# A change to a kernel

A Trainium2 kernel in raw Bass. Each change is traced through the code before it is run; then its result is given, and at the end why.

## The inputs

The reference program's inputs, by name, type and shape:

~~~text
L0_attn_a_X_embed: float32 [8, 512, 256]
L0_attn_a_Wq: float32 [256, 256]
L0_attn_a_bq: float32 [256]
L0_attn_a_Wk: float32 [256, 256]
L0_attn_a_bk: float32 [256]
L0_attn_a_Wv: float32 [256, 256]
L0_attn_a_bv: float32 [256]
L0_attn_a_Wo: float32 [256, 256]
L0_attn_a_bo: float32 [256]
L0_attn_b_W_qkv: float32 [256, 768]
L0_attn_b_b_qkv: float32 [768]
L0_attn_b_W_out: float32 [256, 256]
L0_attn_b_b_out: float32 [256]
L0_attn_b_rel_bias: float32 [513, 16]
L0_ffn_Wg: float32 [256, 8]
L0_ffn_Ws1: float32 [256, 512]
L0_ffn_Ws3: float32 [256, 512]
L0_ffn_Ws2: float32 [512, 256]
L0_ffn_We1: float32 [8, 256, 512]
L0_ffn_We3: float32 [8, 256, 512]
L0_ffn_We2: float32 [8, 512, 256]
~~~

## The kernel

This version passes the check below. Parts that the changes do not touch are left out, as marked.

~~~python
import concourse.bass as bass
from concourse import mybir
from contextlib import ExitStack
F32 = mybir.dt.float32
F32R = mybir.dt.float32r
ALU = mybir.AluOpType
ACT = mybir.ActivationFunctionType
AX = mybir.AxisListType
P = 128
D = 256
KD = D // P
HEADS = 16
DH = D // HEADS
T = 4096
TILES = T // P
EPS = 1e-5
def wait(eng, sem, value):
    if not isinstance(value, int) or value > 0:
        eng.wait_ge(sem, value)
def wait_apart(eng, sem, value):
    wait(eng, sem, value)
    if not isinstance(value, int):
        eng.nop(nofuse=True)
def build_attention_a(nc, x_in, Wq, bq, Wk, bk, Wv, bv, Wo, bo, x_out, v_d, rs_d, slot_rows, ext_sb, ext_d):
    HT = 4
    R = P // HT
    L = R * HEADS
    G = 4
    EXT_COPIES = P // TILES
    SCALE = 1.0 / D
    with ExitStack() as ctx:
        def sb(name, shape, dt=F32):
            return ctx.enter_context(nc.sbuf_tensor("aa_" + name, shape, dt))
        def pb(name):
            return ctx.enter_context(nc.psum_tensor("aa_" + name, [P, 512], F32))
# ... lines 36 to 39 left out
        ident = sb("ident", [P, P])
        ident_r = sb("ident_r", [P, P], F32R)
        w_qkv = sb("w_qkv", [P, KD, 3 * D])
        w_o = sb("w_o", [P, KD, D])
        b_qkv = sb("b_qkv", [P, 3 * D])
# ... lines 45 to 50 left out
        xn = sb("xn", [P, 2, D])
        xn_T = sb("xn_T", [P, 2, KD, P])
        qk = sb("qk", [P, 2, 2 * D])
        v_t = sb("v_t", [P, 2, D])
        parts = sb("parts", [P, 2, HEADS, 8, DH])
        qk_T = sb("qk_T", [P, 2, HT, HEADS, R], F32R)
        k_T = sb("k_T", [P, 2, HT, HEADS * R], F32R)
        neg_max = sb("neg_max", [P, 8])
        e_t = sb("e_t", [P, G, HT, L])
        den = sb("den", [P, G, HT])
        inv = sb("inv", [P, G, HT])
        rs_sb = sb("rs_sb", [P, L])
        rs_t = sb("rs_t", [P, 2, HEADS])
        v_p = sb("v_p", [P, 2, D])
        x_p = sb("x_p", [P, 2, D])
        xb = sb("xb", [P, 2, D])
# ... lines 67 to 74 stand in the diff
        blank_zeroed = sem("blank_zeroed")
        blank_ready = sem("blank_ready")
        blanks_filled = sem("blanks_filled")
        ext_stored = sem("ext_stored")
        w_loaded = sem("w_loaded")
        wq_scaled = sem("wq_scaled")
        ident_zeroed = sem("ident_zeroed")
        ident_ready = sem("ident_ready")
# ... lines 83 to 88 left out
        xn_T_ready = sem("xn_T_ready")
        qk_ps = sem("qk_ps")
        v_ps = sem("v_ps")
        qk_ready = sem("qk_ready")
        v_ready = sem("v_ready")
# ... lines 94 to 97 left out
        t_by_act = sem("t_by_act")
        t_by_dve = sem("t_by_dve")
# ... lines 100 to 103 left out
        exp_done = sem("exp_done")
# ... lines 105 to 114 left out
        y_ready = sem("y_ready")
        y_stored = [sem(f"y_stored{p}") for p in range(2)]
        block = ctx.enter_context(nc.Block())
        def run(eng, step):
            step(0, 0, 0)
            step(1, 1, 0)
            with eng.Fori(1, TILES // 2) as h:
                step(2 * h, 0, h)
                step(2 * h + 1, 1, h)
# ... lines 124 to 135 stand in the diff
            def load_x(j, p, h):
                tile = j % TILES if isinstance(j, int) else sp.snap(j % TILES, min_val=0, max_val=TILES - 1)
                wait(sp, xn_ready, j - 1)
                sp.dma_start(x_t[:, p, :], x_in[bass.ts(tile, P), :]).then_inc(x_loaded[p], 16)
            def store_v(j, p, h):
                wait(sp, v_ready, j + 1)
                sp.dma_start(v_d[bass.ts(j, P), :], v_t[:, p, :]).then_inc(v_stored[p], 16)
            def move_k(j, p, h):
                wait(sp, t_by_act, 2 * j + 2)
                wait(sp, t_by_dve, 2 * j + 2)
                wait(sp, s_done, 16 * (j - 1))
                sp.dma_start(k_T[0:64, p, :, :].bitcast(F32),
# ... lines 148 to 161 left out
            def store_y(j, p, h):
                wait(sp, y_ready, j + 1)
                sp.dma_start(x_out[bass.ts(j, P), :], y_t[:, p, :]).then_inc(y_stored[p], 16)
            for w, part in ((Wq, 0), (Wk, 1), (Wv, 2)):
                sp.dma_start(w_qkv[:, :, part * D:(part + 1) * D], w.rearrange("(k p) n -> p k n", p=P))\
                    .then_inc(w_loaded, 16)
            for b, part in ((bq, 0), (bk, 1), (bv, 2)):
                sp.dma_start(b_qkv[:, part * D:(part + 1) * D], b.partition_broadcast(P)).then_inc(w_loaded, 16)
            sp.dma_start(w_o[:], Wo.rearrange("(k p) n -> p k n", p=P)).then_inc(w_loaded, 16)
# ... lines 171 to 207 left out
        def _(pool):
# ... lines 209 to 212 left out
            nc.gpsimd.memset(ident[:], 0.0).then_inc(ident_zeroed, 1)
            pool.wait_ge(ident_zeroed, 1)
            nc.gpsimd.affine_select(out=ident[:], in_=ident[:], compare_op=ALU.not_equal, fill=1.0, base=0,
                                    pattern=[[-1, P]], channel_multiplier=1).then_inc(ident_ready, 1)
            pool.wait_ge(ident_ready, 1)
            nc.gpsimd.tensor_copy(ident_r[:], ident[:]).then_inc(ident_ready, 1)
            nc.gpsimd.memset(minus_half[:], -0.5).then_inc(ident_zeroed, 1)
            pool.wait_ge(ident_zeroed, 2)
            def normalise(j, p, h):
                wait_apart(pool, mv_done, j + 1)
                nc.gpsimd.tensor_scalar(rstd[:, p:p + 1], mean_var[:, p, 1:2], EPS, None, ALU.add)\
# ... lines 224 to 229 left out
                nc.gpsimd.tensor_scalar(xn[:, p, :], x_t[:, p, :], mean_var[:, p, 0:1], rstd[:, p:p + 1],
                                        ALU.subtract, ALU.mult).then_inc(xn_ready, 1)
            def split(j, p, h):
                wait(pool, qk_ready, j + 1)
                wait_apart(pool, t_ps, 4 * (j - 1))
                for m, hi, lo in ((0, slice(0, 2), slice(2, 4)), (1, slice(4, 8, 2), slice(5, 8, 2))):
                    src = qk[:, p, m * D:(m + 1) * D].rearrange("p (c x) -> p c x", x=DH).unsqueeze(1)\
# ... lines 237 to 240 left out
                for m, hi, lo in ((0, slice(0, 2), slice(2, 4)), (1, slice(4, 8, 2), slice(5, 8, 2))):
                    src = qk[:, p, m * D:(m + 1) * D].rearrange("p (c x) -> p c x", x=DH).unsqueeze(1)\
# ... lines 243 to 246 left out
            def weigh(j, p, h):
                wait(pool, post_loaded[p], 48 * (h + 1))
                wait(pool, y_ready, j - 1)
                nc.gpsimd.tensor_tensor(xb[:, p, :], x_p[:, p, :], b_o[:], ALU.add).then_inc(xb_ready, 1)
                wait(pool, ot_ps, j - 1)
                nc.gpsimd.tensor_tensor(o_t[:, p, :].rearrange("p (c x) -> p c x", x=DH),
# ... lines 253 to 259 left out
            normalise(2, 0, 1)
            split(1, 1, 0)
            def step(i, p, h):
                if has(i, 1):
                    weigh(i - 1, 1 - p, h - 1 + p)
                normalise(i + 3, 1 - p, h + 1 + p)
                split(i + 2, p, h + 1)
            run(pool, step)
# ... lines 268 to 281 stand in the diff
                wait(act, s_done, 16 * (j - 1))
                wait(act, k_T_moved[p], 16 * ((j - p) // 2) if isinstance(j, int) else k_moves(j, p))
                nc.scalar.activation(t_out(p, n), M[T_BANK[n]][:].rearrange("p (c e r) -> p c e r", c=4, e=HT), ACT.Copy)\
                    .then_inc(t_by_act, 1)
            def exp(i, p, g, e):
                n = 16 * i + 4 * g + e
                wait(act, max_done, n + 1)
# ... lines 289 to 295 stand in the diff
                wait(act, rs_stored, 16 * j)
                nc.scalar.activation(rs_sb[:].rearrange("p (r c) -> p r c", c=HEADS),
                                     RS[:].rearrange("p (c r) -> p r c", c=HEADS), ACT.Copy).then_inc(rs_copied, 1)
# ... lines 299 to 305 stand in the diff
            copy_xn_T(0, 0, 0)
            copy_xn_T(1, 1, 0)
            copy_t(0, 0, 0)
            copy_t(0, 0, 2)
            def step(i, p, h):
                for s in range(16):
                    exp(i, p, s // 4, s % 4)
                    if s == ACT_OT and has(i, 2):
                        copy_o_T(i - 2)
                    if s == ACT_RS and has(i, 1):
                        copy_rs(i - 1)
                    if s == ACT_XT:
                        copy_xn_T(i + 2, p, h + 1)
                    if s in ACT_T:
                        copy_t(i + 1, 1 - p, ACT_T[s])
# ... lines 321 to 325 left out
        def _(dve):
            def statistics(j, p):
                wait(dve, x_loaded[p], 16 * (j // 2 + 1) if isinstance(j, int) else 8 * (j - p) + 16)
                wait(dve, mv_done, j)
                nc.vector.bn_stats(stats[:], x_t[:, p, :]).then_inc(stats_done, 1)
                wait(dve, stats_done, j + 1)
                wait_apart(dve, xn_ready, j - 1)
                nc.vector.bn_aggr(mean_var[:, p, :], stats[:]).then_inc(mv_done, 1)
# ... lines 334 to 344 stand in the diff
                wait(dve, s_done, 16 * (j - 1))
                wait(dve, k_T_moved[p], 16 * (j // 2) if isinstance(j, int) else 8 * (j - p))
                nc.vector.tensor_copy(t_out(p, n), M[T_BANK[n]][:].rearrange("p (c e r) -> p c e r", c=4, e=HT))\
# ... lines 348 to 354 stand in the diff
                nc.vector.reciprocal(inv[:, gp, :], den[:, gp, :]).then_inc(inv_done, 1)
            def add_residual(j, p):
# ... lines 357 to 363 stand in the diff
            nc.vector.tensor_scalar(w_qkv[:, :, 0:D], w_qkv[:, :, 0:D], -SCALE, None, ALU.mult).then_inc(wq_scaled, 1)
            nc.vector.tensor_scalar(b_qkv[:, 0:D], b_qkv[:, 0:D], -SCALE, None, ALU.mult).then_inc(wq_scaled, 1)
            dve.wait_ge(wq_scaled, 2)
            statistics(0, 0)
            statistics(1, 1)
            add_qk(0, 0)
            add_v(0, 0)
            statistics(2, 0)
# ... lines 372 to 375 left out
            def step(i, p, h):
                for s in range(16):
# ... lines 378 to 380 left out
                    if s == DVE_Y and has(i, 2):
# ... lines 382 to 384 left out
                    if s == DVE_STATS:
                        statistics(i + 3, 1 - p)
                    if s == DVE_QK:
                        add_qk(i + 2, p)
                    if s == DVE_V:
                        add_v(i + 2, p)
            run(dve, step)
            invert(4 * TILES - 1, 3)
            add_residual(TILES - 2, 0)
            add_residual(TILES - 1, 1)
        @block.tensor
# ... lines 396 to 433 stand in the diff
                                               .bitcast(F32R), ident_r[:])
# ... lines 435 to 442 stand in the diff
                if g == 0:
                    wait(pe, rs_copied, i)
                for e in range(4):
                    last = nc.tensor.matmul(RS[e * R:(e + 1) * R, :], inv[:, g, e:e + 1].broadcast_to([P, R]),
                                            e_t[:, g, e, :], start=g == 0, stop=g == 3)
# ... lines 448 to 463 stand in the diff
            pe.wait_ge(wq_scaled, 2)
            pe.wait_ge(k_T_padded, 1)
            transpose_x(0, 0)
            transpose_x(1, 1)
            for j in range(2):
                for k in range(KD):
                    project_qk(j, j, k)
# ... lines 471 to 473 left out
            def step(i, p, h):
                for s in range(16):
# ... lines 476 to 481 left out
                    if s == PE_OT and has(i, 2):
                        transpose_o(i - 2, p)
                    if s == PE_WO and has(i, 2):
                        output(i - 2, p)
                    if s == PE_XT:
                        transpose_x(i + 2, p)
                    if s in PE_T:
                        transpose_parts(i + 1, 1 - p, PE_T[s])
                    if s in PE_QK:
                        project_qk(i + 2, p, PE_QK.index(s))
                    if s == PE_V:
# ... lines 493 to 503 left out
SEQ = 512
IB = SEQ // P
EXT = SEQ + P - 1 + SEQ - P
TOEP = 2 * SEQ - P
def build_bias_rows(nc, rel_bias, ext_sb):
    NR = 2 * MAX_REL + 1
    LO = EXT // 2 - MAX_REL
    with ExitStack() as ctx:
        def sb(name, shape):
            return ctx.enter_context(nc.sbuf_tensor("rb_" + name, shape, F32))
        def sem(name):
            return ctx.enter_context(nc.semaphore("rb_" + name))
# ... lines 516 to 559 left out
def build_attention_b(nc, x_in, W_qkv, b_qkv_d, W_out, b_out, x_out, ext_d):
    N = TILES
    with ExitStack() as ctx:
        def sb(name, shape, dt=F32):
            return ctx.enter_context(nc.sbuf_tensor("ab_" + name, shape, dt))
        def pb(name):
            return ctx.enter_context(nc.psum_tensor("ab_" + name, [P, 512], F32))
# ... lines 567 to 570 left out
        VW = 32
        ident_r = sb("ident_r", [P, P], F32R)
        ident = ident_r[:].bitcast(F32)
        w_qkv = sb("w_qkv", [P, KD, 3 * D])
        w_o = sb("w_o", [P, KD, D])
        b_qkv = sb("b_qkv", [P, 3 * D])
# ... lines 577 to 583 left out
        xn = sb("xn", [P, 2, D])
        xn_T = sb("xn_T", [P, 2, KD, P])
        qk = sb("qk", [P, 2 * D])
# ... lines 587 to 589 left out
        k_T = sb("k_T", [P, 2, HEADS // 2, SEQ], F32R)
        v_t = sb("v_t", [P, 2, IB, HEADS, VW])
        neg_max = sb("neg_max", [P, 8])
        e_t = sb("e_t", [P, 8, SEQ])
# ... lines 594 to 596 left out
        o_t = sb("o_t", [P, 2, D])
        o_T = sb("o_T", [P, KD, P])
        x_p = sb("x_p", [P, 2, D])
        y_t = sb("y_t", [P, 2, D])
        S = [pb(f"s{i}") for i in range(3)]
        ET = [pb(f"et{i}") for i in range(2)]
        O = pb("o")
        M = [pb(f"m{i}") for i in range(2)]
# ... lines 605 to 618 left out
        xn_T_ready = sem("xn_T_ready")
        qk_ps = sem("qk_ps")
        v_ps = sem("v_ps")
        qk_ready = sem("qk_ready")
        v_ready = sem("v_ready")
# ... lines 624 to 626 left out
        t_by_act = sem("t_by_act")
        t_by_dve = sem("t_by_dve")
# ... lines 629 to 632 left out
        exp_done = sem("exp_done")
# ... lines 634 to 645 left out
        y_ready = sem("y_ready")
# ... lines 647 to 656 left out
        def has(i, back):
            return not isinstance(i, int) or i >= back
        LAG = 5
        PE_QK, PE_OUT, PE_XT, PE_WO, PE_OT, PE_V = 1, 3, 5, 6, 8, 10
        PE_T = {10: 0, 12: 1, 13: 2, 15: 3}
        PE_PV, ACT_O = 11, 12
        ACT_OUT, ACT_XT = 2, 3
        ACT_T = {9: 0, 12: 2, 14: 3}
        DVE_STATS, DVE_QK, DVE_Y, DVE_O, DVE_V, DVE_T1 = 1, 3, 7, 8, 10, 13
        def group_of(s, first):
            return (s - first) // 4 if (s - first) % 4 == 0 else None
        def in_prologue(j):
            return isinstance(j, int) and j < AHEAD
        def qk_of(j):
            return e_T[:, 0, 0, :, :].rearrange("p c t -> p (c t)") if in_prologue(j) and j % 2 else qk[:]
        def parts_of(j):
            lent = e_t[:, 0:4, :].rearrange("p (m a) (b x) -> p m (a b x)", m=2, x=DH)\
# ... lines 674 to 687 left out
        def _(sp):
            def load_x(j, k):
                tile = j % N if isinstance(j, int) else sp.snap(j % N, min_val=0, max_val=N - 1)
                wait(sp, xn_ready, j - 1)
                sp.dma_start(x_t[:, k % 2, :], x_in[bass.ts(tile, P), :]).then_inc(x_loaded[k % 2], 16)
            def move_q(j, k):
                wait_apart(sp, t_by_act, 3 * j + 1)
                wait_apart(sp, t_by_dve, j + 1)
# ... lines 696 to 700 left out
            def load_xp(i, k):
                wait(sp, y_ready, i - 1)
                sp.dma_start(x_p[:, k % 2, :], x_in[bass.ts(i, P), :]).then_inc(xp_loaded[k % 2], 16)
            def store_y(j, k):
                wait(sp, y_ready, j + 1)
                sp.dma_start(x_out[bass.ts(j, P), :], y_t[:, k % 2, :]).then_inc(y_stored[k % 2], 16)
            sp.dma_start(w_qkv[:], W_qkv.rearrange("(k p) n -> p k n", p=P)).then_inc(w_loaded, 16)
            sp.dma_start(b_qkv[:], b_qkv_d.partition_broadcast(P)).then_inc(w_loaded, 16)
            sp.dma_start(w_o[:], W_out.rearrange("(k p) n -> p k n", p=P)).then_inc(w_loaded, 16)
# ... lines 710 to 719 left out
            def step(i, k):
                if not isinstance(i, int) or i + 1 < N:
# ... lines 722 to 735 left out
        def _(pool):
            unity = o_t[:, 0, 0:P]
            nc.gpsimd.memset(unity, 0.0).then_inc(ident_zeroed, 1)
            nc.gpsimd.memset(minus_half[:], -0.5).then_inc(ident_zeroed, 1)
            nc.gpsimd.memset(v_t[:], 0.0).then_inc(v_cleared, 1)
# ... lines 741 to 746 left out
            nc.gpsimd.memset(v_t[:].rearrange("p b i h w -> p (b i h) w")[:, :, DH:DH + 1], 1.0).then_inc(v_ones, 1)
            def normalise(j, k):
                p = k % 2
                wait_apart(pool, mv_done, j + 1)
                nc.gpsimd.tensor_scalar(rstd[:, p:p + 1], mean_var[:, p, 1:2], EPS, None, ALU.add)\
# ... lines 752 to 757 left out
                nc.gpsimd.tensor_scalar(xn[:, p, :], x_t[:, p, :], mean_var[:, p, 0:1], rstd[:, p:p + 1],
                                        ALU.subtract, ALU.mult).then_inc(xn_ready, 1)
            def split(j):
                wait(pool, qk_ready, j + 1)
# ... lines 762 to 770 left out
            def add_bias(i, k):
                wait(pool, xp_loaded[k % 2], own(i, k))
                nc.gpsimd.tensor_tensor(x_p[:, k % 2, :], x_p[:, k % 2, :], b_o[:], ALU.add).then_inc(xb_ready, 1)
# ... lines 774 to 787 left out
        def t_out(n, k):
            at, pairs = k % IB * P, slice(n % 2 * 4, n % 2 * 4 + 4)
            return q_T[:, pairs, at:at + P] if n < 2 else k_T[:, k // IB % 2, pairs, at:at + P]
        def t_out_free(j, k, n):
            return 16 * (j - IB) + 1 if n < 2 else 16 * (j - k % IB - IB)
        T_BANK = [0, 1, 0, 1]
        OT = M[0]
        OUT_T, WO = [M[1][:, 0:D]] * 2
        def XT(j):
            return (S[0] if in_prologue(j) else M[0])[:, 0:D]
        def QK(j):
            return (S[1] if in_prologue(j) else M[0])[:]
        def V(j):
            return (S[2] if in_prologue(j) else M[1])[:, 0:D]
# ... lines 802 to 804 left out
        def _(act):
            def copy_xn_T(j, k):
                wait(act, xt_ps, j + 1)
                wait(act, v_ps, j - 1)
                nc.scalar.activation(xn_T[:, k % 2, :, :], XT(j).rearrange("p (k t) -> p k t", k=KD), ACT.Copy)\
                    .then_inc(xn_T_ready, 1)
            def copy_t(j, k, n):
                wait(act, t_ps, 4 * j + n + 1)
                wait(act, s_done, t_out_free(j, k, n))
                nc.scalar.activation(t_out(n, k), psum_heads(M[T_BANK[n]][:]), ACT.Copy).then_inc(t_by_act, 1)
            def exp(i, s):
                wait(act, max_done, 16 * i + s + 1)
                q = s % 8
                nc.scalar.activation(e_t[:, q, :], e_t[:, q, :], ACT.Exp, bias=neg_max[:, q:q + 1], scale=-1.0)\
                    .then_inc(exp_done, 1)
            def copy_et(i, s):
# ... lines 821 to 824 left out
                nc.scalar.activation(e_T[:, g % 2, s % 4, :, :], psum_heads(ET[0][:]), ACT.Copy).then_inc(et_by_act, 1)
            def copy_o(i, g, k):
# ... lines 827 to 829 left out
                nc.scalar.activation(o_sb[:, (k + g // 4) % 2, g % 4, :], O[:, 0:P], ACT.Copy).then_inc(o_copied, 1)
            def copy_o_T(j):
                wait(act, oT_ps, j + 1)
                wait(act, wo_ps, j)
                nc.scalar.activation(o_T[:], OUT_T.rearrange("p (k t) -> p k t", k=KD), ACT.Copy)\
# ... lines 835 to 842 left out
            def step(i, k):
                for s in range(16):
# ... lines 845 to 852 left out
                    if s == ACT_XT:
                        copy_xn_T(i + AHEAD + 1, k + AHEAD + 1)
                    if s in ACT_T:
                        copy_t(i + AHEAD, k + AHEAD, ACT_T[s])
# ... lines 857 to 864 left out
        def _(dve):
# ... lines 866 to 872 left out
            def add_qk(j):
                wait(dve, qk_ps, j + 1)
                wait(dve, parts_ready, 2 * (j - 1) if in_prologue(j) else 2 * j)
                nc.vector.tensor_tensor(qk_of(j), QK(j), b_qkv[:, 0:2 * D], ALU.add).then_inc(qk_ready, 1)
            def add_v(j, k):
                wait(dve, v_ps, j + 1)
                wait(dve, pv_done, 4 * (j - k % IB - IB))
                nc.vector.tensor_tensor(v_t[:, k // IB % 2, k % IB, :, 0:DH],
                                        V(j).rearrange("p (h x) -> p h x", x=DH),
                                        b_qkv[:, 2 * D:3 * D].rearrange("p (h x) -> p h x", x=DH), ALU.add)\
                    .then_inc(v_ready, 1)
            def copy_t(j, k, n):
                wait(dve, t_ps, 4 * j + n + 1)
                wait(dve, s_done, t_out_free(j, k, n))
                nc.vector.tensor_copy(t_out(n, k), psum_heads(M[T_BANK[n]][:])).then_inc(t_by_dve, 1)
            def add_bias(i, k, s):
# ... lines 889 to 892 left out
                nc.vector.tensor_tensor_reduce(out=e_t[:, s % 8, :], in0=S[(k * 16 + s) % 3][:],
                                               in1=toep[:, s, at:at + SEQ], scale=1.0, scalar=3.0e38, op0=ALU.add,
                                               op1=ALU.min, accum_out=neg_max[:, s % 8:s % 8 + 1])\
# ... lines 896 to 902 left out
            def divide(j, k):
                groups = OT[:].rearrange("p (h w) -> p h w", w=VW)
# ... lines 905 to 909 left out
                nc.vector.tensor_tensor(o_t[:, k % 2, :].rearrange("p (h x) -> p h x", x=DH), groups[:, :, 0:DH],
                                        rec[:].unsqueeze(2).broadcast_to([P, HEADS, DH]), ALU.mult)\
                    .then_inc(norm_done, 1)
            def add_residual(j, k):
# ... lines 914 to 916 left out
                nc.vector.tensor_tensor(y_t[:, k % 2, :], WO, x_p[:, k % 2, :], ALU.add)\
                    .then_inc(y_ready, 1)
# ... lines 919 to 921 left out
            nc.vector.tensor_scalar(w_qkv[:, :, 0:D], w_qkv[:, :, 0:D], -1.0 / DH ** 0.5, None, ALU.mult)\
                .then_inc(wq_scaled, 1)
            nc.vector.tensor_scalar(b_qkv[:, 0:D], b_qkv[:, 0:D], -1.0 / DH ** 0.5, None, ALU.mult)\
# ... lines 925 to 939 left out
            def step(i, k):
                for s in range(16):
                    if isinstance(i, int) and i == 0 and s % 4 == 0:
# ... lines 943 to 950 left out
                    if s == DVE_QK:
                        add_qk(i + AHEAD)
                    if s == DVE_V:
                        add_v(i + AHEAD, k + AHEAD)
                    if s == DVE_Y and has(i, 3):
                        add_residual(i - 3, k + BODY - 3)
                    if s == DVE_STATS:
# ... lines 958 to 966 left out
        def _(pe):
            def transpose_x(j, k):
                wait(pe, xn_ready, j + 1)
                if in_prologue(j):
                    wait(pe, xn_T_ready, j)
                elif isinstance(j, int) and j == AHEAD:
                    wait(pe, t_by_act, 3 * j - 1)
                else:
                    wait(pe, qk_ready, j)
                for c in range(KD):
                    last = nc.tensor.transpose(XT(j)[:, c * P:(c + 1) * P], xn[:, k % 2, c * P:(c + 1) * P], ident[:])
                last.then_inc(xt_ps, 1)
            def project_qk(j, k):
                wait(pe, xn_T_ready, j + 1)
                if in_prologue(j):
                    wait(pe, qk_ready, j)
                else:
                    wait(pe, t_by_act, 3 * j - 1)
                for c in range(KD):
                    last = nc.tensor.matmul(QK(j), xn_T[:, k % 2, c, :], w_qkv[:, c, 0:2 * D],
                                            start=c == 0, stop=c == KD - 1)
                last.then_inc(qk_ps, 1)
            def project_v(j, k):
                if in_prologue(j):
                    wait(pe, v_ready, j)
                else:
                    wait(pe, t_by_act, 3 * j)
                wait(pe, y_ready, j - AHEAD - 2)
                for c in range(KD):
                    last = nc.tensor.matmul(V(j), xn_T[:, k % 2, c, :], w_qkv[:, c, 2 * D:3 * D],
                                            start=c == 0, stop=c == KD - 1)
                last.then_inc(v_ps, 1)
            def transpose_parts(j, n):
                wait(pe, parts_ready, 2 * (j + 1))
                if in_prologue(j) and n < 2:
                    wait(pe, t_by_act, 3 * j - 1 + n)
                elif n == 0:
                    wait(pe, qk_ready, j + 1)
                    if not isinstance(j, int) or j >= AHEAD:
                        wait(pe, xn_T_ready, j + 2)
                    wait(pe, norm_done, j - AHEAD - 1)
                elif n == 1:
                    wait(pe, v_ready, j + 1)
                elif n == 2:
                    wait(pe, t_by_act, 3 * j + 1)
                else:
                    wait(pe, t_by_dve, j + 1)
                kind, unit = (F32, ident) if in_prologue(j) and j % 2 else (F32R, ident_r[:])
                for c in range(4):
                    m = n % 2 * 4 + c
                    last = nc.tensor.transpose(M[T_BANK[n]][:, c * P:(c + 1) * P].bitcast(kind),
# ... lines 1018 to 1020 left out
            def scores(i, k, s):
                n = 16 * i + s
                wait(pe, max_done, n - 1 if k == 0 and s < 2 else n - 2)
                if s == 0 and k % IB == 0:
                    wait(pe, t_by_act, 3 * (i + IB))
                    wait(pe, t_by_dve, i + IB)
                if s == 0:
                    wait(pe, q_moved[k % 2], 32 * (i // 2 + 1) if isinstance(i, int) else 16 * (i - k % 2) + 32)
                nc.tensor.matmul(S[(k * 16 + s) % 3][:], q_apart[:, k % 2, s, :],
                                 k_T[:, k // IB % 2, s // 2, :], start=True, stop=True).then_inc(s_done, 1)
            def transpose_e(i, s):
                n = 16 * i + s
                wait(pe, exp_done, n + 1)
                wait(pe, et_by_dve if s % 2 else et_by_act, 8 * i + s // 2)
                for c in range(IB):
                    last = nc.tensor.transpose(ET[s % 2][:, c * P:(c + 1) * P], e_t[:, s % 8, c * P:(c + 1) * P],
                                               ident[:])
                last.then_inc(et_ps, 1)
            def values(group, gk):
# ... lines 1040 to 1043 left out
                for c in range(IB):
                    for q in range(4):
                        last = nc.tensor.matmul(O[q * VW:(q + 1) * VW, 0:P], v_t[:, b, c, gk % 4 * 4 + q, :],
                                                e_T[:, gk % 2, q, c, :], start=c == 0, stop=c == IB - 1)
                last.then_inc(pv_done, 1)
            def transpose_o(j, k):
                wait(pe, o_copied, 4 * (j + 1))
                for g in range(HEADS // 4):
                    last = nc.tensor.transpose(OT[:, g * P:(g + 1) * P], o_sb[:, k % 2, g, :], ident[:])
                last.then_inc(ot_ps, 1)
            def transpose_out(j, k):
                wait(pe, norm_done, j + 1)
                for c in range(KD):
                    last = nc.tensor.transpose(OUT_T[:, c * P:(c + 1) * P], o_t[:, k % 2, c * P:(c + 1) * P],
                                               ident[:])
                last.then_inc(oT_ps, 1)
            def output(j):
                wait(pe, o_T_ready, j + 1)
                for c in range(KD):
                    last = nc.tensor.matmul(WO, o_T[:, c, :], w_o[:, c, :], start=c == 0, stop=c == KD - 1)
# ... lines 1064 to 1075 left out
            pe.wait_ge(xn_T_ready, AHEAD)
            pe.wait_ge(qk_ready, AHEAD)
            pe.wait_ge(v_ready, AHEAD)
            def step(i, k):
                m = i + AHEAD
                for s in range(16):
                    scores(i, k, s)
                    if s == PE_QK:
                        project_qk(m, k + AHEAD)
                    if s == PE_OUT and has(i, 3):
                        wait(pe, t_by_act, 3 * m)
                        transpose_out(i - 3, k + BODY - 3)
                    if s == PE_WO and has(i, 3):
                        output(i - 3)
                    if s == PE_OT and has(i, 2):
                        wait(pe, xn_T_ready, m + 2)
                        transpose_o(i - 2, k)
                    if s == PE_V:
                        project_v(m, k + AHEAD)
                    if s in PE_T:
                        transpose_parts(m, PE_T[s])
                    if s == PE_XT:
# ... lines 1098 to 1108 left out
            wait(pe, t_by_act, 3 * (N + AHEAD))
# ... lines 1110 to 1112 left out
            for j in range(N - 3, N):
                transpose_out(j, j)
                output(j)
                wait(pe, y_ready, j + 1)
# ... lines 1117 to 1126 left out
GT = 4
GROUPS = TILES // GT
ROW = D + 2
def build_ffn(nc, tag, x_in, Wg, Ws1, Ws3, Ws2, We1, We3, We2, x_out, rows_d):
    with ExitStack() as ctx:
        def sb(name, shape, dt=F32):
            return ctx.enter_context(nc.sbuf_tensor(tag + name, shape, dt))
        def sem(name):
            return ctx.enter_context(nc.semaphore(tag + name))
        ident = sb("ident", [P, P])
# ... lines 1137 to 1148 left out
        with ExitStack() as c1:
            def sb1(name, shape, dt=F32):
                return c1.enter_context(nc.sbuf_tensor(tag + name, shape, dt))
            def sem1(name):
                return c1.enter_context(nc.semaphore(tag + name))
# ... lines 1154 to 1161 left out
            xn = sb1("xn", [P, 2, GT, D])
            xn_T = sb1("xn_T", [P, 2, GT, KD, P])
            XT = [c1.enter_context(nc.psum_tensor(tag + f"xt{i}", [P, 512], F32)) for i in range(4)]
# ... lines 1165 to 1175 left out
            xn_T_ready = sem1("xn_T_ready")
# ... lines 1177 to 1202 left out
            def _(pool):
                nc.gpsimd.memset(ident[:], 0.0).then_inc(consts_ready, 1)
                nc.gpsimd.memset(minus_half[:], -0.5).then_inc(consts_ready, 1)
                pool.wait_ge(consts_ready, 2)
                nc.gpsimd.affine_select(out=ident[:], in_=ident[:], compare_op=ALU.not_equal, fill=1.0, base=0,
                                        pattern=[[-1, P]], channel_multiplier=1).then_inc(consts_ready, 1)
                def step(g, p):
                    wait_apart(pool, mv_done, GT * g + GT)
                    nc.gpsimd.tensor_scalar(rstd[:, p, :], mean_var[:, p, :, 1], EPS, None, ALU.add)\
# ... lines 1212 to 1221 left out
            def _(dve):
# ... lines 1223 to 1231 left out
                def normalise(g, r):
# ... lines 1233 to 1237 left out
                    for i in range(GT):
                        last = nc.vector.tensor_scalar(xn[:, p, i, :], x_t[:, r, i, :], mean_var[:, p, i, 0:1],
# ... lines 1240 to 1262 left out
            def _(act):
                def step(g, p, start=False):
# ... lines 1265 to 1267 left out
                    for q in range(2):
                        wait(act, xt_ps, 2 * g + q + 1)
                        wait(act, gl_ps, g - 1)
                        nc.scalar.activation(xn_T[:, p, 2 * q:2 * q + 2, :, :],
                                             XT[2 * p + q][:].rearrange("p (a k t) -> p a k t", a=2, k=KD), ACT.Copy)\
                            .then_inc(xn_T_ready, 1)
                    if not start:
                        copy_gl(g - 1, 1 - p)
                def copy_gl(g, p):
                    wait(act, gl_ps, g + 1)
                    wait(act, lt_ps, g - 1)
                    nc.scalar.activation(gl_sb[:, p, :], GL[p][0:E, :], ACT.Copy).then_inc(gl_copied, 1)
# ... lines 1280 to 1285 left out
                for whole, parts in ((s_up_whole, s_up), (s_down_whole, s_down)):
                    nc.scalar.activation(parts[0][:], whole[:], ACT.Copy).then_inc(s_high_ready, 1)
# ... lines 1288 to 1291 left out
            def _(pe):
                def transpose_xn(g, p):
                    wait(pe, xn_ready, g + 1)
                    for q in range(2):
                        wait(pe, xn_T_ready, 2 * g + q - 3)
# ... lines 1297 to 1301 left out
                def gate_logits(g, p):
                    wait(pe, xn_T_ready, 2 * g + 2)
# ... lines 1304 to 1334 left out
        with ExitStack() as c2:
            def sb2(name, shape, dt=F32):
                return c2.enter_context(nc.sbuf_tensor(tag + name, shape, dt))
            def sem2(name):
                return c2.enter_context(nc.semaphore(tag + name))
            def pb2(name):
                return c2.enter_context(nc.psum_tensor(tag + name, [P, 512], F32))
# ... lines 1342 to 1374 left out
            y_t = sb2("y_t", [P, 2, D])
            A = [pb2(f"a{i}") for i in range(2)]
            B = [pb2(f"b{i}") for i in range(2)]
            X = pb2("x")
# ... lines 1379 to 1401 left out
            y_ready = sem2("y_ready")
# ... lines 1403 to 1412 left out
            def _(sp):
# ... lines 1414 to 1416 left out
                def store_sum(t, p):
                    wait(sp, y_ready, t + 1)
                    sp.dma_start(x_out[bass.ts(t, P), :], x_r[:, p, :]).then_inc(x_r_stored[p], 16)
                def load_x(t, r):
# ... lines 1421 to 1426 left out
                    if not fixed:
                        wait_apart(sp, y_ready, passed)
# ... lines 1429 to 1451 left out
            def _(pool):
# ... lines 1453 to 1494 left out
                def add_y(t, r):
# ... lines 1496 to 1498 left out
                    wait(pool, y_ready, t + 1)
# ... lines 1500 to 1554 left out
            def _(dve):
# ... lines 1556 to 1581 left out
                nc.vector.tensor_tensor(mask[:], hot[:, 0, :, :], hot[:, 1, :, :], ALU.add).then_inc(mask_ready, 1)
# ... lines 1583 to 1634 left out
                def weigh_y(t, r):
                    wait(dve, y_ps, t + 1)
                    wait(dve, added, 16 * (t - TILES - 1))
                    nc.vector.tensor_scalar(y_t[:, r % 2, :], Y[r % 2][:, 0:D], x_t[:, r, 0, D + 1:ROW], None, ALU.mult)\
                        .then_inc(y_ready, 1)
                def add_residual(t, r):
# ... lines 1641 to 1643 left out
                    nc.vector.scalar_tensor_tensor(x_r[:, p, :], Y[p][:, 0:D], 1.0 / (1 + TOP), x_r[:, p, :],
                                                   ALU.mult, ALU.add).then_inc(y_ready, 1)
# ... lines 1646 to 1681 left out
            def _(pe):
# ... lines 1683 to 1718 left out
                def down(t, p, e):
                    wait(pe, hid_T_ready, t + 1)
                    wait(pe, y_ready, t - 1)
# ... lines 1722 to 1776 left out
def build_network(nc, x, a_w, b_w, f_w, out):
# ... lines 1778 to 1785 left out
    W_qkv, b_qkv, W_out, b_out, rel_bias = b_w
# ... lines 1787 to 1812 left out
~~~

## The check

Each version is built for the chip and then run in the instruction-level simulator with its race detector on. The run must end, and the outputs must be finite and agree with the reference within bounds. A version can fail by a data race, a semaphore race, a deadlock, NaN or inf, wrong values, a read of memory that it has not written, or a refusal by the build. The simulator fills memory that was never written with NaN and refuses most reads of bytes that still belong to an earlier tile. The race detector takes semaphore waits and drains, with what follows from them, as order. Queue order serves between TensorE's matmuls and transposes, except in the row-tile case below; on another engine it does not order a compute instruction's write after an earlier compute instruction's read, whatever the distance. It also counts as data races, when nothing orders them, two engines on one PSUM bank and 32-partition quadrant, reads included; two matmuls from different row tiles of one tiling mode into one bank and quadrant; and two Pool instructions in which different Q7 cores both read or both write the same 16 partitions, the cores being counted from each operand's start partition. A wait on an engine's compute instruction covers its earlier compute instructions. Most reads of SBUF or PSUM bytes last written under another tensor's name are refused, padding included.

## Change 1, to the kernel above

~~~diff
--- before.py
+++ after.py
@@ -67,8 +67,8 @@
         o_t = sb("o_t", [P, 2, D])
         o_T = sb("o_T", [P, KD, P])
         y_t = sb("y_t", [P, 2, D])
-        S = [pb(f"s{i}") for i in range(4)]
-        M = [pb(f"m{i}") for i in range(3)]
+        S = [pb(f"s{i}") for i in range(5)]
+        M = [pb(f"m{i}") for i in range(2)]
         RS = pb("rs")
         blank = sb("blank", [P, D + 2])
         blank_no = sb("blank_no", [P, 1], mybir.dt.int32)
@@ -124,12 +124,12 @@
         def has(i, back):
             return not isinstance(i, int) or i >= back
         PE_R = {1: -2, 5: -1, 9: 0, 13: 1}
-        PE_OT, PE_WO, PE_XT, PE_QK, PE_V = 0, 3, 5, (11, 13), 14
-        PE_T = {6: 0, 7: 1, 9: 2, 10: 3}
-        ACT_OT, ACT_RS, ACT_XT = 0, 3, 4
-        ACT_T = {5: 0, 8: 2}
+        PE_OT, PE_WO, PE_XT, PE_QK, PE_V = 2, 4, 6, (12, 13), 14
+        PE_T = {7: 0, 8: 1, 10: 2, 11: 3}
+        ACT_OT, ACT_RS, ACT_XT = 1, 3, 5
+        ACT_T = {6: 0, 9: 2}
         DVE_INV = {3: -1, 7: 0, 11: 1, 15: 2}
-        DVE_Y, DVE_STATS, DVE_QK, DVE_V = 4, 9, 13, 15
+        DVE_Y, DVE_STATS, DVE_QK, DVE_V = 5, 10, 13, 14
         DVE_T = {8: 1, 11: 3}
         @block.sync
         def _(sp):
@@ -268,14 +268,18 @@
             weigh(TILES - 1, 1, TILES // 2 - 1)
         def t_out(p, n):
             return qk_T[:, p, :, 4 * n:4 * n + 4, :].rearrange("p e c r -> p c e r")
-        T_BANK = [0, 2, 0, 1]
-        XT_BANK, QK_BANK, V_BANK, OT_BANK, WO_BANK = 1, 2, 0, 1, 1
+        T_BANK = [1, 0, 1, 0]
+        XT, OT, V = M[0][:, 0:D], M[0][:, 0:D], M[0][:, D:2 * D]
+        QK, WO = M[1][:], M[1][:, 0:D]
+        S_BANK = [0, 1, 2, 3, 0, 4, 1, 2, 0, 3, 4, 1, 0, 2, 3, 4]
+        def since(s):
+            return next(d for d in range(1, 17) if S_BANK[(s - d) % 16] == S_BANK[s])
         @block.scalar
         def _(act):
             def copy_xn_T(j, p, h):
                 wait(act, xt_ps, j + 1)
                 wait(act, v_ps, j - 1)
-                nc.scalar.activation(xn_T[:, p, :, :], M[XT_BANK][:, 0:D].rearrange("p (k t) -> p k t", k=KD),
+                nc.scalar.activation(xn_T[:, p, :, :], XT.rearrange("p (k t) -> p k t", k=KD),
                                      ACT.Copy).then_inc(xn_T_ready, 1)
             def copy_t(j, p, n):
                 wait(act, t_ps, 4 * j + n + 1)
@@ -289,7 +293,7 @@
                 if e == 0:
                     wait(act, rs_done, 4 * (i - 1) + g + 1)
                 shift = neg_max[:, 4 * (g % 2) + e:4 * (g % 2) + e + 1]
-                nc.scalar.activation(e_t[:, g, e, :], S[e][:], ACT.Exp, bias=shift,
+                nc.scalar.activation(e_t[:, g, e, :], S[S_BANK[4 * g + e]][:], ACT.Exp, bias=shift,
                                      scale=-1.0, accum_out=den[:, g, e:e + 1]).then_inc(exp_done, 1)
             def copy_rs(j):
                 wait(act, rs_done, 4 * (j + 1))
@@ -299,7 +303,7 @@
             def copy_o_T(j):
                 wait(act, ot_ps, j + 1)
                 wait(act, wo_ps, j)
-                nc.scalar.activation(o_T[:], M[OT_BANK][:, 0:D].rearrange("p (k t) -> p k t", k=KD), ACT.Copy)\
+                nc.scalar.activation(o_T[:], OT.rearrange("p (k t) -> p k t", k=KD), ACT.Copy)\
                     .then_inc(o_T_ready, 1)
             def k_moves(j, p):
                 return 8 * (j - p)
@@ -334,11 +338,11 @@
             def add_qk(j, p):
                 wait(dve, qk_ps, j + 1)
                 wait(dve, parts_ready, 2 * (j - 1))
-                nc.vector.tensor_tensor(qk[:, p, :], M[QK_BANK][:], b_qkv[:, 0:2 * D], ALU.add).then_inc(qk_ready, 1)
+                nc.vector.tensor_tensor(qk[:, p, :], QK, b_qkv[:, 0:2 * D], ALU.add).then_inc(qk_ready, 1)
             def add_v(j, p):
                 wait(dve, v_ps, j + 1)
                 wait(dve, v_stored[p], 16 * (j // 2) if isinstance(j, int) else 8 * (j - p))
-                nc.vector.tensor_tensor(v_t[:, p, :], M[V_BANK][:, 0:D], b_qkv[:, 2 * D:3 * D], ALU.add)\
+                nc.vector.tensor_tensor(v_t[:, p, :], V, b_qkv[:, 2 * D:3 * D], ALU.add)\
                     .then_inc(v_ready, 1)
             def copy_t(j, p, n):
                 wait(dve, t_ps, 4 * j + n + 1)
@@ -348,7 +352,7 @@
                     .then_inc(t_by_dve, 1)
             def maximum(i, g, e):
                 wait(dve, s_done, 16 * i + 4 * g + e + 1)
-                nc.vector.tensor_reduce(neg_max[:, 4 * (g % 2) + e:4 * (g % 2) + e + 1], S[e][:], AX.X, ALU.min)\
+                nc.vector.tensor_reduce(neg_max[:, 4 * (g % 2) + e:4 * (g % 2) + e + 1], S[S_BANK[4 * g + e]][:], AX.X, ALU.min)\
                     .then_inc(max_done, 1)
             def invert(group, gp):
                 wait(dve, exp_done, 4 * (group + 1))
@@ -357,7 +361,7 @@
                 wait(dve, wo_ps, j + 1)
                 wait(dve, xb_ready, j + 1)
                 wait(dve, y_stored[p], 16 * (j // 2) if isinstance(j, int) else 8 * (j - p))
-                nc.vector.tensor_tensor(y_t[:, p, :], M[WO_BANK][:, 0:D], xb[:, p, :], ALU.add).then_inc(y_ready, 1)
+                nc.vector.tensor_tensor(y_t[:, p, :], WO, xb[:, p, :], ALU.add).then_inc(y_ready, 1)
             nc.vector.memset(k_T[64:P, :, :, :].rearrange("p b e c -> p (b e c)").bitcast(F32), 0.0)\
                 .then_inc(k_T_padded, 1)
             dve.wait_ge(w_loaded, 8 * 16)
@@ -396,38 +400,44 @@
         def _(pe):
             def transpose_x(j, p):
                 wait(pe, xn_ready, j + 1)
-                wait(pe, y_ready, j - 3)
+                if not isinstance(j, int) or j >= 2:
+                    wait(pe, t_by_dve, 2 * (j - 1))
+                    wait(pe, v_ready, j)
                 wait(pe, xn_T_ready, j)
                 for k in range(KD):
-                    last = nc.tensor.transpose(M[XT_BANK][:, k * P:(k + 1) * P], xn[:, p, k * P:(k + 1) * P], ident[:])
+                    last = nc.tensor.transpose(XT[:, k * P:(k + 1) * P], xn[:, p, k * P:(k + 1) * P], ident[:])
                 last.then_inc(xt_ps, 1)
             def project_qk(j, p, k):
                 if k == 0:
                     wait(pe, xn_T_ready, j + 1)
-                    wait(pe, t_by_dve, 2 * (j - 1) + 1 if not isinstance(j, int) or j >= 2 else 0)
+                    wait(pe, t_by_act, 2 * j if not isinstance(j, int) or j >= 2 else 0)
                     wait(pe, qk_ready, j)
-                product = nc.tensor.matmul(M[QK_BANK][:], xn_T[:, p, k, :], w_qkv[:, k, 0:2 * D],
+                product = nc.tensor.matmul(QK, xn_T[:, p, k, :], w_qkv[:, k, 0:2 * D],
                                            start=k == 0, stop=k == KD - 1)
                 if k == KD - 1:
                     product.then_inc(qk_ps, 1)
             def project_v(j, p):
-                wait(pe, t_by_act, 2 * j if not isinstance(j, int) or j >= 2 else 0)
+                wait(pe, t_by_dve, 2 * j if not isinstance(j, int) or j >= 2 else 0)
                 wait(pe, v_ready, j)
+                if isinstance(j, int) and j < 2:
+                    wait(pe, xn_T_ready, 2)
                 for k in range(KD):
-                    last = nc.tensor.matmul(M[V_BANK][:, 0:D], xn_T[:, p, k, :], w_qkv[:, k, 2 * D:3 * D],
+                    last = nc.tensor.matmul(V, xn_T[:, p, k, :], w_qkv[:, k, 2 * D:3 * D],
                                             start=k == 0, stop=k == KD - 1)
                 last.then_inc(v_ps, 1)
             def transpose_parts(j, p, n):
                 wait(pe, parts_ready, 2 * (j + 1))
                 start = isinstance(j, int) and j == 0
                 if n == 0:
+                    wait(pe, qk_ready, j + 1 + start)
+                    wait(pe, y_ready, j - 2)
+                elif n == 1:
+                    wait(pe, xn_T_ready, j + 2)
                     wait(pe, v_ready, j + 1 + start)
-                elif n == 1:
-                    wait(pe, qk_ready, j + 1 + start)
                 elif n == 2:
                     wait(pe, t_by_act, 2 * j + 1)
                 else:
-                    wait(pe, xn_T_ready, j + 2)
+                    wait(pe, t_by_dve, 2 * j + 1)
                 for c in range(4):
                     last = nc.tensor.transpose(M[T_BANK[n]][:, c * P:(c + 1) * P].bitcast(F32R),
                                                parts[:, p, 4 * n + c, :, :].rearrange("p a x -> p (a x)")
@@ -435,8 +445,8 @@
                 last.then_inc(t_ps, 1)
             def scores(i, p, g, e):
                 n = 16 * i + 4 * g + e
-                wait(pe, exp_done, n - 3)
-                nc.tensor.matmul(S[e][:], k_T[:, p, e, g * P:(g + 1) * P],
+                wait(pe, exp_done, n - since(4 * g + e) + 1)
+                nc.tensor.matmul(S[S_BANK[4 * g + e]][:], k_T[:, p, e, g * P:(g + 1) * P],
                                  qk_T[:, p, e, :, :].rearrange("p c r -> p (c r)"), start=True, stop=True).then_inc(s_done, 1)
             def row_sums(i, group, g):
                 wait(pe, inv_done, group + 1)
@@ -448,16 +458,19 @@
                 last.then_inc(rs_done, 1)
             def transpose_o(j, p):
                 wait(pe, out_ready, j + 1)
+                wait(pe, v_ready, min(j + 4, TILES + 2) if isinstance(j, int) else j + 4)
                 if isinstance(j, int) and j >= TILES - 2:
                     wait(pe, t_by_dve, 2 * (TILES + 1))
-                    wait(pe, y_ready, j)
                 for k in range(KD):
-                    last = nc.tensor.transpose(M[OT_BANK][:, k * P:(k + 1) * P], o_t[:, p, k * P:(k + 1) * P], ident[:])
+                    last = nc.tensor.transpose(OT[:, k * P:(k + 1) * P], o_t[:, p, k * P:(k + 1) * P], ident[:])
                 last.then_inc(ot_ps, 1)
             def output(j, p):
                 wait(pe, o_T_ready, j + 1)
+                wait(pe, qk_ready, min(j + 4, TILES + 2) if isinstance(j, int) else j + 4)
+                if isinstance(j, int):
+                    wait(pe, y_ready, j)
                 for k in range(KD):
-                    last = nc.tensor.matmul(M[WO_BANK][:, 0:D], o_T[:, k, :], w_o[:, k, :],
+                    last = nc.tensor.matmul(WO, o_T[:, k, :], w_o[:, k, :],
                                             start=k == 0, stop=k == KD - 1)
                 last.then_inc(wo_ps, 1)
             pe.wait_ge(ident_ready, 2)
~~~

### Trace

1. Hunks in order.
- PSUM: S goes from 4 to 5 banks, M from 3 to 2. RS stays.
- The slot constants for PE, ACT and DVE move.
- New bank views: XT and OT = M0 columns 0:256, V = M0 columns 256:512, QK = M1, WO = M1 columns 0:256, `T_BANK = [1, 0, 1, 0]`, plus S_BANK and `since`.
- `copy_xn_T`, `exp`, `copy_o_T`, `add_qk`, `add_v`, `maximum` and `add_residual` use the new views.
- PE waits change in `transpose_x`, `project_qk`, `project_v`, `transpose_parts`, `scores`, `transpose_o` and `output`.

2. Space and legality. 5 + 2 + 1 = 8 banks of [P, 512] F32, exactly PSUM's eight 2 KiB banks per partition, as the Trainium skill gives them. Views are at most 512 columns wide. Only ACT, DVE and PE touch them. XT and OT are sliced again with constant column ranges.

3. Score banks. With S_BANK = [0,1,2,3,0,4,1,2,0,3,4,1,0,2,3,4], `since` for s = 0..15 is 4,6,5,5,4,6,5,5,4,6,5,5,4,6,5,5. `wait(pe, exp_done, n - since(4 * g + e) + 1)` therefore covers exp n-since, the bank's last user.
- First trip: s=4 waits 1 (exp 0, bank 0); s=5 waits 0 (bank 4 unused); s=6 waits 2 (exp 1, bank 1).
- Step i, s=1: bank 1 was last at s=11 of step i-1, which is n-6. This matches.

Exp follows `max_done`, so the DVE read is covered too. Does the longer lead harm `neg_max`? Slot n%8 was last read by exp n-8, and maximum n follows score n, which follows at latest exp n-6. Covered.

4. M0 order in step i: V(i+1) from step i-1, OT(i-2) at s=2, XT(i+2) at s=6, T1(i+1) at s=8, T3(i+1) at s=11, V(i+2) at s=14.
- OT(j=i-2) waits `v_ready` j+4 = i+2, so V(i+1) has been read.
- XT(i+2) carries no wait on the OT copy in its own body. Can ACT still be reading OT(i-2)? `output(i-2)` sits earlier on PE at s=4 and waits `o_T_ready` i-1. Closed.
- T1(j=i+1) waits `xn_T_ready` j+2 = i+3, the copy of XT(i+2).
- T3 waits `t_by_dve` 2j+1, the copy of T1.
- V(j=i+2) waits `t_by_dve` 2j = 2(i+2), both DVE copies of parts i+1.

5. M1 order: QK(i+1), WO(i-2) at s=4, T0 at s=7, T2 at s=10, QK(i+2) at s=12 and 13.
- WO waits `qk_ready` j+4 = i+2, the add of QK(i+1).
- T0(j=i+1) waits `y_ready` j-2 = i-1, so residual i-2 has read WO.
- T2 waits `t_by_act` 2j+1.
- QK(i+2) waits `t_by_act` 2(i+2).

The `y_ready` wait in `output` is for integer j only. In the loop, WO(i-3) was closed by T0 of step i-1. Between the two QK halves PE writes only S or RS, so its accumulation group stays alone in M1.

6. Prologue. XT(0); XT(1) waits `xn_T_ready` 1. V(0) shares M0 with XT(1) and waits `xn_T_ready` 2; ACT makes that copy without needing V, as `v_ps` j-1 is 0. V(1) waits `v_ready` 1. T0(0) waits `qk_ready` 2 and T1(0) waits `v_ready` 2; the old pair waited the same two counts exchanged. T1(0) wants `xn_T_ready` 2, already made. Step 0: XT(2) waits `t_by_dve` 2 and `v_ready` 2, both prologue products. The exact prologue lines are partly left out.

7. Tail. `transpose_o(30)` waits `v_ready` min(34, 34); V indices 0..33 give 34. `t_by_dve` 66 = 2·33. `output(30)` waits `qk_ready` 34. For j=31 the min caps 35 at 34, so no wait is unreachable. The removed `y_ready` j raises a question: does OT(31) overwrite OT(30) while ACT reads it? The old wait `y_ready` 31 needed `output(30)` ahead of `transpose_o(31)` on PE, or the passing version would hang. That same order puts `o_T_ready` 31 first. `output(31)` waits `y_ready` 31 for WO(30). Closed.

8. Deadlock, middle trip.
- ACT s=1 needs OT from PE s=2; score 2 needs exp of the previous step only.
- ACT s=3 needs the row sum of PE s=5, unchanged: scores 4 and 5 need exp 0 and exp -1.
- ACT s=5 needs XT at PE s=6; score 6 needs exp 1.
- ACT s=6 needs T0 at PE s=7; score 7 needs exp 2, and `y_ready` comes from DVE s=5, which needs WO at PE s=4, which needs ACT s=1.
- DVE s=8 needs T1 at PE s=8, which needs ACT s=5.
- ACT s=9 needs T2 at PE s=10, which needs ACT s=6.
- DVE s=11 needs T3 at PE s=11, which needs DVE s=8.
- PE s=12 needs ACT s=9, whose exp 9 needs score 9.
- DVE s=13 needs QK of PE s=13. DVE s=14 needs V of PE s=14, which needs DVE s=11.

Each edge goes to earlier work. The place of `scores` among the left-out PE lines is not shown.

9. Does the new `v_ready` wait before y tie SP's stores in a ring? OT(i-2) needs `add_v(i+1)`, which needs store i-1. In the old DVE queue `add_v(i+1)` at step i-1 s=15 already preceded residual i-2 at step i s=4, so y already depended on it. No new edge reaches SP.

10. SBUF side. `xn_T` reuse waits `v_ps` j-1, which on PE also follows both QK halves of j-2. `o_T` reuse waits `wo_ps` j. `qk` reuse waits `parts_ready`. `t_out` and its `s_done` waits are unchanged. All these survive the removed waits.

11. Semaphores: every changed line is a wait; no increment or clear is added. PE gains some register-valued waits, four in `transpose_x` instead of three. Whether the builder objects cannot be read from the code.

12. Weighing. No fault stands. The riskiest access is XT(i+2) over OT(i-2) in M0, closed by `wait(pe, o_T_ready, j + 1)` in `output`; next is T0 over WO in M1, closed by `wait(pe, y_ready, j - 2)`. The residual doubt is the left-out step lines. The forecast is a pass.

Verdict before the run: it passes the check (chance of passing: 87 in 100).

### Result

The version passed the check. It also gave the right result on a Trainium2 chip.

## Why change 1 passed

A near version failed with a data race:

~~~text
PsumBankConflict: PSUM bank conflict (core 0): Activation READ(aa_m0) and the earlier PE WRITE(aa_m0) both use PSUM bank 5, partitions 0-31, and nothing orders them: the earlier instruction is PE instruction #13 and engine Activation is only synchronized with PE instructions through #9.
Prior Instruction I-1314 :  PE Matmult out=[dt.float32@aa_m0_set+256:[[512, 128], [1, 256]]] in=[dt.float32@aa_w_qkv_set+1280:[[1536, 128], [1, 256]], dt.float32@aa_xn_T_set+128:[[512, 128], [1, 128]]] start_tensor_calc=False stop_tensor_calc=True tile_size=(128, 128) tile_position=(0, 0)  update:S[aa_v_ps]++1
[cut]
~~~

From that version to this one:

~~~diff
--- before.py
+++ after.py
@@ -125,10 +125,10 @@
             return not isinstance(i, int) or i >= back
         PE_R = {1: -2, 5: -1, 9: 0, 13: 1}
-        PE_OT, PE_WO, PE_XT, PE_QK, PE_V = 0, 3, 5, (11, 13), 14
-        PE_T = {6: 0, 7: 1, 9: 2, 10: 3}
-        ACT_OT, ACT_RS, ACT_XT = 0, 3, 4
-        ACT_T = {5: 0, 8: 2}
+        PE_OT, PE_WO, PE_XT, PE_QK, PE_V = 2, 4, 6, (12, 13), 14
+        PE_T = {7: 0, 8: 1, 10: 2, 11: 3}
+        ACT_OT, ACT_RS, ACT_XT = 1, 3, 5
+        ACT_T = {6: 0, 9: 2}
         DVE_INV = {3: -1, 7: 0, 11: 1, 15: 2}
-        DVE_Y, DVE_STATS, DVE_QK, DVE_V = 4, 9, 13, 15
+        DVE_Y, DVE_STATS, DVE_QK, DVE_V = 5, 10, 13, 14
         DVE_T = {8: 1, 11: 3}
         @block.sync
@@ -403,4 +403,5 @@
                 if not isinstance(j, int) or j >= 2:
                     wait(pe, t_by_dve, 2 * (j - 1))
+                    wait(pe, v_ready, j)
                 wait(pe, xn_T_ready, j)
                 for k in range(KD):
@@ -419,4 +420,6 @@
                 wait(pe, t_by_dve, 2 * j if not isinstance(j, int) or j >= 2 else 0)
                 wait(pe, v_ready, j)
+                if isinstance(j, int) and j < 2:
+                    wait(pe, xn_T_ready, 2)
                 for k in range(KD):
                     last = nc.tensor.matmul(V, xn_T[:, p, k, :], w_qkv[:, k, 2 * D:3 * D],
@@ -456,4 +459,5 @@
             def transpose_o(j, p):
                 wait(pe, out_ready, j + 1)
+                wait(pe, v_ready, min(j + 4, TILES + 2) if isinstance(j, int) else j + 4)
                 if isinstance(j, int) and j >= TILES - 2:
                     wait(pe, t_by_dve, 2 * (TILES + 1))
~~~

Merging XT, OT and V into `M[0]` puts `project_v` on the bank ACT reads in `copy_xn_T`. The weakest spot is the prologue: V(0) can be written while ACT still reads XT(1). The loop's guards do not act there, since `wait(pe, v_ready, j)` is 0 for j = 0 and the `t_by_dve` wait applies only from j = 2. What holds is `if isinstance(j, int) and j < 2: wait(pe, xn_T_ready, 2)` in `project_v`.

The near version lacked that line. Its message names a PE write of V: columns from 256 of `aa_m0`, weights at +1280 = 768 + 512, `xn_T` at +128, so p = 0, k = 1, with `update:S[aa_v_ps]`. The unordered party is an ACT read of `aa_m0`, bank 5, partitions 0-31. The part of the message shown here has no line for the reader; XT(1) is the likely one, because `project_qk` of tile 0 already waits for the copy of XT(0).

Deciding rule, from the check and the PSUM page: two engines on one bank and quadrant need an order, even on disjoint columns, here 0:256 and 256:512. The kernel before the change kept XT in `M[1]` and V in `M[0]`, so no such pair existed. The two added `v_ready` waits guard other pairs, and the slot moves only change the schedule; the separate removal of these was not run.

The trace in hindsight. The deciding step was 6: V(0) "shares M0 with XT(1) and waits `xn_T_ready` 2", which is the guard the near version lacked. Step 12 instead ranked XT(i+2) over OT(i-2) as riskiest; the near run broke at V(0), though step 6 had closed it. Steps 6, 7 and 8 leaned on prologue, tail and step lines left out. The pass settles for the simulator the doubts over the place of `scores` and over the builder accepting four waits in `transpose_x`; the result also reports a correct run on the chip.

To carry over. When a change packs buffers into a PSUM bank that had been separate, check the prologue trips, where loop waits evaluate to 0 or are skipped, for one engine's write beside another engine's read of that bank, even in disjoint columns.
